# A change to a kernel

A Trainium2 kernel in raw Bass. Each change is traced through the code before it is run; then its result is given, and at the end why.

## The inputs

From the reference program:

~~~python
kernel_name = 'mk_prb_d4_jaxref_r8_775e81'
~~~

The reference program's inputs, by name, type and shape:

~~~text
L0_attn_inputs: float32 [16, 256, 128]
L0_attn_W_in: float32 [128, 512]
L0_attn_K_conv: float32 [4, 1, 256]
L0_attn_b_conv: float32 [256]
L0_attn_W_x: float32 [128, 96]
L0_attn_W_dt: float32 [64, 256]
L0_attn_b_dt: float32 [256]
L0_attn_A_log: float32 [256, 16]
L0_attn_D: float32 [256]
L0_attn_W_out: float32 [256, 128]
L0_attn_b_out: float32 [128]
L0_ffn_norm_weight: float32 [128]
L0_ffn_router_weight: float32 [16, 128]
L0_ffn_router_bias: float32 [16]
L0_ffn_fc1_weight: float32 [12, 512, 128]
L0_ffn_fc1_bias: float32 [12, 512]
L0_ffn_fc2_weight: float32 [12, 128, 512]
L0_ffn_fc2_bias: float32 [12, 128]
L0_ffn_constant_vectors: float32 [2, 128]
L1_attn_Wq: float32 [128, 128]
L1_attn_bq: float32 [128]
L1_attn_Wk: float32 [128, 128]
L1_attn_bk: float32 [128]
L1_attn_Wv: float32 [128, 128]
L1_attn_bv: float32 [128]
L1_attn_Wo: float32 [128, 128]
L1_attn_bo: float32 [128]
L1_ffn_w1: float32 [8, 352, 128]
L1_ffn_w2: float32 [8, 128, 352]
L1_ffn_w3: float32 [8, 352, 128]
L1_ffn_new_w1: float32 [1, 352, 128]
L1_ffn_new_w2: float32 [1, 128, 352]
L1_ffn_new_w3: float32 [1, 352, 128]
L1_ffn_gate_weight: float32 [8, 128]
L1_ffn_new_gate_weight: float32 [1, 128]
L1_ffn_gate_bias: float32 [1]
L2_attn_w_qkv: float32 [128, 384]
L2_attn_b_qkv: float32 [384]
L2_attn_a_q: float32 [8, 16]
L2_attn_b_q: float32 [16, 8]
L2_attn_a_v: float32 [8, 16]
L2_attn_b_v: float32 [16, 8]
L2_attn_w_proj: float32 [128, 128]
L2_attn_b_proj: float32 [128]
L2_ffn_ln_g: float32 [128]
L2_ffn_ln_b: float32 [128]
L2_ffn_attn_w: float32 [128, 128]
L2_ffn_attn_b: float32 [128]
L2_ffn_gate_w: float32 [128, 8]
L2_ffn_w1: float32 [8, 128, 512]
L2_ffn_b1: float32 [8, 512]
L2_ffn_w2: float32 [8, 512, 128]
L2_ffn_b2: float32 [8, 128]
L2_ffn_next_w: float32 [128, 128]
L2_ffn_next_b: float32 [128]
L3_attn_ln_g: float32 [128]
L3_attn_ln_b: float32 [128]
L3_attn_W_in: float32 [128, 640]
L3_attn_b_in: float32 [640]
L3_attn_W_out: float32 [256, 128]
L3_attn_b_out: float32 [128]
L3_attn_gamma_q: float32 [128]
L3_attn_beta_q: float32 [128]
L3_attn_gamma_k: float32 [128]
L3_attn_beta_k: float32 [128]
L3_ffn_wg: float32 [128, 8]
L3_ffn_w1: float32 [8, 128, 512]
L3_ffn_b1: float32 [8, 512]
L3_ffn_w2: float32 [8, 512, 128]
L3_ffn_b2: float32 [8, 128]
~~~

## The kernel

This version passes the check below. Parts that the changes do not touch are left out, as marked.

~~~python
from collections import namedtuple
from contextlib import ExitStack, contextmanager
import concourse.bass as bass
from concourse import mybir
F32 = mybir.dt.float32
BF16 = mybir.dt.bfloat16
I32 = mybir.dt.int32
ALU = mybir.AluOpType
ACT = mybir.ActivationFunctionType
AX_X = mybir.AxisListType.X
P = 128
D = 128
BATCH, T = 16, 256
N = BATCH * T
NT = N // P
# ... lines 16 to 25 left out
E1, H1 = 9, 352
H1_CUTS = [(0, 128), (128, 128), (256, 96)]
TILES1 = (2 * N + E1 * (P - 1)) // P
E2, F2 = 8, 512
EG = 256
E3, CAP3, F3 = 8, 640, 512
FC = F0 // P
class Names:
    pass
# ... lines 35 to 46 left out
def section(nc, title, *names):
    sems = [nc.alloc_semaphore(f"{title}_{n}") for n in names]
    with ExitStack() as ctx:
        def sb(name, shape, dt=F32):
            return ctx.enter_context(nc.sbuf_tensor(f"{title}_{name}", shape, dt))
        yield namedtuple("Section", names + ("sems", "sb"))(*sems, sems, sb)
    nc.clear_and_free_semaphores(sems)
    nc.all_engine_barrier()
def rows(ap):
    return ap.rearrange("p a b -> p (a b)")
def setup(nc, g, t, x_in):
    with section(nc, "setup", "filled", "consts") as s, nc.Block() as block:
        @block.sync
        def _(sp):
            n = NT // len(x_in)
            for i, arrived in enumerate(x_in):
                sp.dma_start(g.x[:, i * n:(i + 1) * n, :],
                             t["x"].rearrange("(t p) d -> p t d", p=P)[:, i * n:(i + 1) * n, :]).then_inc(arrived, 16)
        @block.gpsimd
        def _(pool):
            for b, v in ((g.ident, 0.0), (g.ident_b, 0.0), (g.ones_b, 1.0), (g.before, 0.0),
                         (g.ones_row, 1.0), (g.zeros, 0.0)):
                nc.gpsimd.memset(b[:], v).then_inc(s.filled, 1)
            pool.wait_ge(s.filled, 6)
            for b in (g.ident, g.ident_b):
                nc.gpsimd.affine_select(out=b[:], in_=b[:], compare_op=ALU.not_equal, fill=1.0, base=0,
                                        pattern=[[-1, P]], channel_multiplier=1).then_inc(s.consts, 1)
            nc.gpsimd.affine_select(out=g.before[:], in_=g.before[:], compare_op=ALU.is_ge, fill=1.0, base=0,
# ... lines 75 to 87 stand in the diff
        stats = s.sb("stats", [P, NT, 6])
        mv = g.mv
        std = s.sb("std", [P, NT])
        rstd = g.rstd
        inv = s.sb("inv", [P, NT])
        cols = s.sb("norm_cols", [P, 2])
        n_cols = 0
        second_row = second is not None and second.row is not None
        if second_row:
            wr = s.sb("norm_row", [P, D])
        if second:
# ... lines 99 to 104 stand in the diff
                nonlocal n_cols
                for c, col in enumerate((scale_col, bias_col)):
                    if col is not None:
                        sp.dma_start(cols[:, c:c + 1], col).then_inc(s.cols_in, 16)
                        n_cols += 16
                if router is not None:
                    sp.dma_start(W[:], router).then_inc(s.router_in, 16)
                if router_scale is not None:
# ... lines 113 to 127 stand in the diff
            def _(dve):
                if raw:
                    nc.vector.tensor_scalar(centre[:], g.ident[:], -1.0 / D, None, ALU.add).then_inc(s.centre_set, 1)
                for i in range(NT):
                    if arriving and i % (NT // len(arriving)) == 0:
                        dve.wait_ge(arriving[i * len(arriving) // NT], 16)
# ... lines 134 to 139 left out
                nc.vector.tensor_scalar(rstd[:], mv[:, :, 1], LN_EPS, None, ALU.add).then_inc(s.var_ready, 1)
                dve.wait_ge(s.std_ready, 1)
                step.step(nc.vector.reciprocal(inv[:], std[:]))
                step.step(nc.vector.tensor_tensor(rstd[:], rstd[:], inv[:], ALU.mult))
                step.step(nc.vector.tensor_tensor(rstd[:], rstd[:], inv[:], ALU.mult))
                step.step(nc.vector.tensor_scalar(rstd[:], rstd[:], -0.5, 1.5, ALU.mult, ALU.add))
                step.step(nc.vector.tensor_tensor(rstd[:], rstd[:], inv[:], ALU.mult))
                if n_cols:
                    dve.wait_ge(s.cols_in, n_cols)
                if second:
                    second_variance(nc, g, dve, s.r2_step, var2)
                if router_scale is not None:
                    dve.wait_ge(s.router_in, 32)
                    nc.vector.tensor_scalar(W[:], W[:], wc[:, 0:1], None, ALU.mult).then_inc(s.router_scaled, 1)
                for i in range(NT):
                    nc.vector.tensor_scalar(dst[:, i, :], src[:, i, :], mv[:, i, 0:1], rstd[:, i:i + 1],
                                            ALU.subtract, ALU.mult).then_inc(s.xn_ready, 1)
                if second:
                    second_root(nc, dve, s.r2_step, s.r2_sqrt, var2, std2, inv2, second.r2)
                if second_row:
                    dve.wait_ge(s.row_in, 16)
                    for i in range(NT):
                        if i % G == 0:
                            dve.wait_ge(s.turned, i // G + 1)
# ... lines 164 to 169 stand in the diff
                    pe.wait_ge(s.t_ready, b + 1)
                    for i in range(b * G, (b + 1) * G):
                        ins = nc.tensor.matmul(g.ps[:, LB, i * n_exp:(i + 1) * n_exp], dst_t[:, i * P:(i + 1) * P], W[:],
                                               start=True, stop=True)
                    ins.then_inc(s.logits_done, 1)
                if router_scale is not None:
                    pe.wait_ge(s.router_scaled, 1)
                elif router is not None and not raw:
                    pe.wait_ge(s.router_in, 16)
                turned_rows = src if raw else dst
                for i in range(NT):
                    b = i // G
                    if i % G == 0 and b >= LB:
                        pe.wait_ge(s.t_ready, b - LB + 1)
                    if not raw:
                        pe.wait_ge(s.xn_ready, i + 1)
                    ins = nc.tensor.transpose(g.ps[:, b % LB, (i % G) * P:(i % G + 1) * P], turned_rows[:, i, :], g.ident[:])
                    if i % G == G - 1:
                        ins.then_inc(s.turned, 1)
                        if raw and b == 1:
                            pe.wait_ge(s.router_in, 16)
                            pe.wait_ge(s.centre_set, 1)
                            nc.tensor.matmul(g.ps[:, LB - 1, 0:n_exp], centre[:], W[:], start=True,
                                             stop=True).then_inc(s.centred, 1)
                            pe.wait_ge(s.w_ready, 1)
                        if router is not None and b >= 2:
                            logits(b - 2)
                if router is not None:
# ... lines 198 to 203 stand in the diff
                    act.wait_ge(s.var_ready, 1)
                    nc.scalar.activation(std[:], rstd[:], ACT.Sqrt).then_inc(s.std_ready, 1)
# ... lines 206 to 213 stand in the diff
                    roots()
                if n_cols:
                    act.wait_ge(s.cols_in, n_cols)
                for b in range(NT // G):
                    if raw and b == 2:
                        act.wait_ge(s.centred, 1)
                        nc.scalar.copy(W[:], g.ps[:, LB - 1, 0:n_exp]).then_inc(s.w_ready, 1)
                    act.wait_ge(s.turned, b + 1)
                    to = dst_t[:, b * G * P:(b + 1) * G * P]
                    if scale_col is not None:
                        nc.scalar.activation(to, g.ps[:, b % LB, :], ACT.Identity, scale=cols[:, 0:1],
                                             bias=cols[:, 1:2]).then_inc(s.t_ready, 1)
                    else:
# ... lines 227 to 233 stand in the diff
    c.step(v.tensor_tensor(var[:], g.mv[:, :, 1], g.rstd[:], ALU.mult))
    c.step(v.tensor_tensor(var[:], var[:], g.rstd[:], ALU.mult))
    c.step(v.tensor_scalar(var[:], var[:], LN_EPS, None, ALU.add))
def second_root(nc, dve, step, root, var, std, inv, r2):
    c = Chain(dve, step, 3)
# ... lines 239 to 248 left out
def mamba_front(nc, g, t, u, gate_d, delta, bc3, r, disp, ybuf, scattered, f):
# ... lines 250 to 257 left out
    with section(nc, "front", *ROUTE, "xz_ready", "gate_ready", "gate_out0", "gate_out1", "act_done", "biased",
# ... lines 259 to 268 left out
        with ExitStack() as early:
            job = routing(nc, g, s, lambda name, shape, dt=F32: early.enter_context(
                nc.sbuf_tensor(f"route0_{name}", shape, dt)), t, "route0", E0, 2, CAP0, FIRST_MLP0, r, banks=(4, 5),
                scale=r.r2[:])
# ... lines 273 to 284 left out
        with nc.Block() as block:
            @block.sync
            def _(sp):
                for dst, src in ((w_dt_in, "m_w_dt_in"), (w_bc, "m_w_bc"), (w_dt, "m_w_dt"), (b_dt, "m_b_dt")):
                    sp.dma_start(dst[:], t[src]).then_inc(s.delta_in, 16)
                sp.dma_start(b_out[:], t["m_b_out"].to_broadcast([P, D])).then_inc(s.b_out_in, 16)
                for dst, src in ((f.a_neg, "m_a_log"), (f.d_col, "m_d"), (f.w_out, "m_w_out")):
                    sp.dma_start(dst[:], t[src]).then_inc(f.scan_in, 16)
                for i in range(2):
                    sp.dma_start(ybuf[NEAR + i:NEAR + i + 1, :], t["f0_const"][1 - i:2 - i, :]).then_inc(s.near_in, 16)
                sp.dma_start(ybuf[NEAR + 2:NEAR + 2 + N, :].rearrange("(t p) d -> p t d", p=P),
                             g.xn[:]).then_inc(s.near_in, 16)
                sp.dma_start(ybuf[NEAR + 2 + N:NEAR + 3 + N, :], g.zeros[0:1, 0:D]).then_inc(s.near_in, 16)
                for b in range(BATCH):
                    sp.wait_ge(s.gate_ready, b + 1)
                    sp.dma_start(gate_d[:, :, b * T:(b + 1) * T], gate[:, b % 2]).then_inc(gate_out[b % 2], 16)
                for p in range(2):
                    sp.wait_ge(gate_out[p], BATCH // 2 * 16)
                sp.wait_ge(s.near_in, 64)
            @block.gpsimd
            def _(pool):
                job.gpsimd(pool)
                pool.wait_ge(s.r_placed, 1)
                scatter(nc, pool, scattered, g.xn, disp, r, 2)
            @block.tensor
            def _(pe):
                def chunk(ch):
                    x = g.xn_t[:, cols(ch)]
# ... lines 313 to 332 left out
                for b in range(BATCH):
# ... lines 334 to 342 left out
                    for c in range(DC):
                        for i, (k, shift) in enumerate(SHIFTS):
                            lo, hi = max(0, -shift), T - max(0, shift)
                            nc.tensor.matmul(g.ps[:, 2 * p, c * T + lo:c * T + hi], f.wk[:, k, c * P:(c + 1) * P],
                                             g.xn_t[:, at + lo + shift:at + hi + shift], start=(i == 0),
                                             stop=(i == len(SHIFTS) - 1))
                    for c in range(DC):
                        ins = nc.tensor.matmul(g.ps[:, 2 * p + 1, c * T:(c + 1) * T],
                                               f.w[:, DI + c * P:DI + (c + 1) * P],
                                               g.xn_t[:, at:at + T], start=True, stop=True)
# ... lines 353 to 360 left out
            def _(act):
                def high(ch):
                    act.wait_ge(s.dt_ready, ch + 1)
                    nc.scalar.copy(bc3[:, cols(ch)], g.ps[0:KBC, bc_bank(ch), :]).then_inc(s.high_done, 1)
                def lower(ch):
                    act.wait_ge(s.rem_done, ch + 1)
                    nc.scalar.copy(bc3[0:2 * W, cols(ch)], rem[0:2 * W, ch % 2]).then_inc(s.copied, 1)
# ... lines 368 to 370 left out
                def exponent(ch):
                    act.wait_ge(s.abs_done, ch + 1)
                    nc.scalar.activation(e[:, :, cols(ch)], e[:, :, cols(ch)], ACT.Exp,
                                         scale=-1.0).then_inc(s.exp_done, 1)
# ... lines 375 to 417 left out
                nc.scalar.activation(f.a_neg[:], f.a_neg[:], ACT.Exp).then_inc(s.neg_a, 1)
                logarithm(NCH - 1)
            @block.vector
            def _(dve):
# ... lines 422 to 475 left out
def mamba_scan(nc, g, t, u, gate_d, delta, bc3, sel, disp, ybuf, r, scattered, f):
# ... lines 477 to 486 left out
    GRP, SLOTS = 4, 4
# ... lines 488 to 491 left out
    with section(nc, "scan", *names, "skip_made", "skip_used", "zeroed", "du_ready", "b_ready", "b_copied", "bu_made",
# ... lines 493 to 510 left out
        gathered = s.sems[:NGRP]
# ... lines 512 to 527 left out
        with nc.Block() as block:
            @block.sync
            def _(sp):
# ... lines 531 to 538 left out
                def load_tokens(e):
                    if e >= 2:
                        sp.wait_ge(s.turned, e - 1)
# ... lines 542 to 567 left out
            def _(pool):
# ... lines 569 to 611 left out
            def _(pe):
# ... lines 613 to 657 left out
                def expert(q, part):
# ... lines 659 to 687 left out
                    if e is not None and part == 1:
# ... lines 689 to 694 left out
                        ins.then_inc(s.turned, 1)
# ... lines 696 to 718 left out
            def _(act):
# ... lines 720 to 730 left out
                def copy_b(q):
# ... lines 732 to 736 left out
                    nc.scalar.copy(rows(b_sb[:, q % 2]), g.ps[:, BO, :]).then_inc(s.b_copied, 1)
                def take_out(b):
                    act.wait_ge(s.o_ready, b + 1)
                    nc.scalar.copy(rows(g.x[:, b * QT:(b + 1) * QT, :]), g.ps[:, BO, 0:QT * D]).then_inc(s.o_taken, 1)
                def expert(q):
                    e = phase(q, A_TURN)
                    if e is not None:
                        act.wait_ge(s.turned, e + 1)
                        if e >= 1:
                            act.wait_ge(s.h_ready, e * FC)
                        nc.scalar.copy(ext[:], g.ps[:, E0_BANK, :]).then_inc(s.xt_ready, 1)
# ... lines 748 to 757 left out
                def weigh(j, k):
# ... lines 759 to 763 left out
                    for i in range(GRP):
                        ins = nc.scalar.activation(g.ps[:, weighted_bank[k], i * D:(i + 1) * D],
                                                   gb[:, j % SLOTS, k, i, :], ACT.Copy,
                                                   scale=r.w[:, k, j * GRP + i:j * GRP + i + 1])
# ... lines 768 to 790 left out
            def _(dve):
# ... lines 792 to 844 left out
def scatter(nc, pool, done, src, disp, r, top, tiles=range(NT)):
# ... lines 846 to 850 left out
ROUTE = ("r_in", "r_iota", "r_step", "r_shift", "r_exp", "r_chosen", "r_pos", "r_placed", "r_done")
def routing(nc, g, s, sb, t, title, n_exp, top, cap, first, r, banks=(1, 2), scale=None):
    E, K = n_exp, top
    LB, (POS, TOT) = 7, banks
# ... lines 855 to 887 left out
    def sync(sp):
        if title == "route1":
            sp.dma_start(bias[:], t["f1_gate_b"].to_broadcast([P, E])).then_inc(s.r_in, 16)
    def tensor(pe):
        pe.wait_ge(s.r_chosen, 1)
        ch = chosen[:].rearrange("p t e -> p (t e)")
        nc.tensor.matmul(g.ps[:, POS, 0:NT * E], g.before[:], ch, start=True, stop=True)
        nc.tensor.matmul(g.ps[:, TOT, 0:NT * E], g.ones_b[:], ch, start=True, stop=True).then_inc(s.r_pos, 1)
    def scalar(act):
        act.wait_ge(s.r_shift, 1)
        if title == "route0":
            nc.scalar.activation(val[:, 0, :], sm[:], ACT.Tanh, scale=0.5)
            nc.scalar.activation(val[:, 1, :], sm[:], ACT.Tanh, scale=-0.5).then_inc(s.r_exp, 1)
        else:
            nc.scalar.activation(p[:], lg[:], ACT.Sigmoid if title == "route1" else ACT.Exp
                                 ).then_inc(s.r_exp, 1)
    def vector(dve):
        vector_choice(dve)
        vector_place(dve)
    choice_steps = 0
    def vector_choice(dve):
# ... lines 909 to 920 left out
        lps = g.ps[:, LB, 0:NT * E].rearrange("p (t e) -> p t e", e=E)
        if scale is not None:
            c.step(v.tensor_tensor(lg[:], lps, per_token(scale), ALU.mult))
# ... lines 924 to 926 left out
        if biased:
            c.step(v.tensor_tensor(p[:] if title == "route0" else lg[:], lps, per_expert(bias[:]), ALU.add))
        if title == "route3":
            c.step(v.tensor_reduce(mx[:], lg[:], AX_X, ALU.max))
            c.step(v.tensor_tensor(lg[:], lg[:], per_token(mx[:]), ALU.subtract))
        if title != "route0":
            dve.sem_inc(s.r_shift, 1)
            dve.wait_ge(s.r_exp, 1)
        if title == "route3":
# ... lines 936 to 947 left out
        if title == "route0":
# ... lines 949 to 956 left out
    def vector_place(dve):
# ... lines 958 to 965 left out
        if cap is None:
# ... lines 967 to 980 left out
        if cap is None:
# ... lines 982 to 987 left out
        else:
            c.step(v.tensor_scalar(keep[:], slot[:], float(cap), None, ALU.is_lt))
            c.step(v.scalar_tensor_tensor(out=slot[:], in0=rm[:], scalar=-float(cap), in1=slot[:],
                                          op0=ALU.mult, op1=ALU.add))
            c.step(v.tensor_scalar(slot[:], slot[:], float((E - first) * cap), None, ALU.add))
            kept = keep
            if first:
                kept = far
                c.step(v.scalar_tensor_tensor(out=far[:], in0=rm[:], scalar=float(E - first), in1=keep[:],
# ... lines 997 to 1001 left out
            if first:
# ... lines 1003 to 1005 left out
                c.step(v.scalar_tensor_tensor(out=scat[:], in0=rm[:], scalar=float((E - first) * cap - (E - first + 1)),
# ... lines 1007 to 1009 left out
                c.step(v.scalar_tensor_tensor(out=scat[:], in0=rm[:], scalar=float(E - first + 1), in1=scat[:],
# ... lines 1011 to 1014 left out
            if title == "route0":
# ... lines 1016 to 1027 left out
    def gpsimd(pool):
        nc.gpsimd.iota(rev[:], pattern=[[-1, E]], base=E, channel_multiplier=0,
                       allow_small_or_imprecise_dtypes=True).then_inc(s.r_iota, 1)
        nc.gpsimd.iota(jot[:], pattern=[[1, TILES1]], base=0, channel_multiplier=0,
                       allow_small_or_imprecise_dtypes=True).then_inc(s.r_iota, 1)
        nc.gpsimd.iota(token[:], pattern=[[P, NT]], base=0, channel_multiplier=1,
                       allow_small_or_imprecise_dtypes=True).then_inc(s.r_iota, 1)
    job = Names()
# ... lines 1036 to 1069 stand in the diff
    xin = sb("xin", [P, 2, D])
    xt = sb("xt", [P, 2, P])
    a = sb("a", [P, 2, H1])
    h = sb("h", [P, 2, H1])
    ht = sb("ht", [P, 2, NH, P])
    yo = sb("yo", [P, 2, D])
    x_in, stored = (s.x_in0, s.x_in1), (s.stored0, s.stored1)
    def load_tokens(sp, j):
        sp.dma_start(xin[:, j % 2, :], disp[j * P:(j + 1) * P, :]).then_inc(x_in[j % 2], 16)
# ... lines 1079 to 1082 left out
    def sync(sp):
        for j in range(2, NJ):
            sp.wait_ge(s.turned, j - 1)
            load_tokens(sp, j)
    def tensor(pe):
        pe.wait_ge(r.weights_in, 32)
        expert = {}
        def load_expert(j):
            if j < NJ:
                expert[j] = pe.value_load(r.tile_e[0:1, j:j + 1], min_val=0, max_val=E1 - 1)
        def transpose(j):
            if j >= NJ:
                return
            pe.wait_ge(x_in[j % 2], (j // 2 + 1) * 16)
            if j >= 4:
                pe.wait_ge(s.y_out, j - 3)
            nc.tensor.transpose(g.ps[:, 4 * (j % 2), 0:P], xin[:, j % 2, :], g.ident[:]).then_inc(s.turned, 1)
# ... lines 1100 to 1110 left out
        def turn_hidden(j):
# ... lines 1112 to 1115 left out
            for c, (lo, n) in enumerate(H1_CUTS):
                ins = nc.tensor.transpose(g.ps[0:n, 4 * p + 3, c * P:(c + 1) * P], h[:, p, lo:lo + n], g.ident[:])
# ... lines 1118 to 1143 left out
    def scalar(act):
        nc.scalar.preload_act_table(ACT.Silu)
        def silu(j):
            if j >= NJ:
                return
            act.wait_ge(s.ab_ready, j + 1)
            if j >= 2:
                act.wait_ge(s.h_ready, j - 1)
            nc.scalar.activation(a[:, j % 2, :], g.ps[:, 4 * (j % 2) + 1, 0:H1], ACT.Silu).then_inc(s.a_ready, 1)
        silu(0)
        for j in range(NJ):
            silu(j + 1)
            act.wait_ge(s.ht_turned, j + 1)
            if j >= 2:
                act.wait_ge(s.y_ready, j - 1)
            p, n = j % 2, H1_CUTS[-1][1]
            nc.scalar.copy(ht[:, p, 0:2, :], g.ps[:, 4 * p + 3, 0:2 * P].rearrange("p (c t) -> p c t", c=2))
            nc.scalar.copy(ht[0:n, p, 2, :], g.ps[0:n, 4 * p + 3, 2 * P:3 * P]).then_inc(s.ht_ready, 1)
    def vector(dve):
        def take(j):
            if j >= NJ:
                return
            dve.wait_ge(s.turned, j + 1)
# ... lines 1167 to 1192 left out
    def gpsimd(pool):
        for j in range(NJ):
            pool.wait_ge(s.y_out, j + 1)
            pool.dma_start(ybuf[j * P:(j + 1) * P, :], yo[:, j % 2, :]).then_inc(stored[j % 2], 16)
        for p in range(2):
            pool.wait_ge(stored[p], len(range(p, NJ, 2)) * 16)
    job = Names()
    job.sync, job.tensor, job.scalar, job.vector, job.gpsimd = sync, tensor, scalar, vector, gpsimd
    job.first_tokens = first_tokens
    return job
def layer1(nc, g, t, m_out):
    with ExitStack() as c:
        r = Names()
# ... lines 1206 to 1209 left out
        disp = nc.dram_tensor("disp1", (TILES1 * P, D), F32, kind="Internal").ap()
# ... lines 1211 to 1213 left out
        m = c.enter_context(section(nc, "moe1", "scattered", "weights_in"))
        r.scattered, r.weights_in = m.scattered, m.weights_in
        w13 = c.enter_context(nc.sbuf_tensor("grouped_w13", [P, E1, 2 * H1], F32))
        w2 = c.enter_context(nc.sbuf_tensor("grouped_w2", [P, E1, len(H1_CUTS) * D], F32))
        def weights(sp):
            sp.dma_start(w13[:], t["f1_w13"]).then_inc(r.weights_in, 16)
            sp.dma_start(w2[:], t["f1_w2"]).then_inc(r.weights_in, 16)
        def prologue(loads, fill):
            with section(nc, "mixes", "mix_in0", "mix_in1") as mixes:
                k = lora_buffers(mixes.sb)
                def prefetch(sp):
                    lora_loads(sp, t, k, mixes.sems)
                    loads(sp)
                def pool_job(pool, rows_done):
# ... lines 1228 to 1236 stand in the diff
def layer3(nc, g, t, out):
    with ExitStack() as c:
        r = Names()
        r.rows_i = c.enter_context(nc.sbuf_tensor("rows3", [P, 1, NT], I32))
        r.scat_i = c.enter_context(nc.sbuf_tensor("places3", [P, 1, NT], I32))
        r.w = c.enter_context(nc.sbuf_tensor("w3", [P, 1, NT], F32))
        disp = nc.dram_tensor("disp3", (E3 * CAP3, D), F32, kind="Internal").ap()
        ybuf = nc.dram_tensor("ybuf3", (E3 * CAP3, D), F32, kind="Internal").ap()
        r.r2 = c.enter_context(nc.sbuf_tensor("factor3", [P, NT], F32))
        r.row = None
        gated_and_experts(nc, g, t, out, disp, ybuf, r)
def gated_and_experts(nc, g, t, out, disp, ybuf, r):
# ... lines 1249 to 1251 left out
    NC = E3 * len(CUTS)
# ... lines 1253 to 1255 left out
    GRP = 4
# ... lines 1257 to 1260 left out
    with section(nc, "gau", *ROUTE, *names, "w_in", "xs_ready", "turned", "xt_ready",
# ... lines 1262 to 1275 left out
        ex_in, ew_in, stored = (s.ex_in0, s.ex_in1), (s.ew_in0, s.ew_in1), (s.stored0, s.stored1)
        def weights(sp):
            for dst, src in ((ln_g, t["a3_g"]), (ln_b, t["a3_b"]), (w, t["a3_w"]), (bu, t["a3_bu"]),
                             (bz, t["a3_bz"]), (bv, t["a3_bv"].to_broadcast([P, EG])), (qk, t["a3_qk"]),
                             (wo, t["a3_wo"]), (bo, t["a3_bo"].to_broadcast([P, D]))):
# ... lines 1281 to 1287 stand in the diff
        xt = s.sb("xt", [P, 4, T])
        zt = s.sb("zt", [P, T])
        ut = s.sb("ut", [P, 2, EC, T])
        vb = s.sb("vb", [P, 2, QT, EG])
# ... lines 1292 to 1302 left out
        gathered = s.sems[len(ROUTE):len(ROUTE) + NGRP]
# ... lines 1304 to 1313 left out
        with nc.Block() as block:
            @block.sync
            def _(sp):
# ... lines 1317 to 1319 left out
                def load_tokens(e):
                    if e >= 2:
                        sp.wait_ge(s.e_turned, 2 * e - 2)
                    sp.dma_start(exin[:, e % 2], disp[e * CAP3:(e + 1) * CAP3, :].rearrange("(t p) d -> p t d", p=P)
# ... lines 1324 to 1332 left out
                for c in range(NC):
                    if c % 2 == 1 and c // 2 + 2 < E3:
                        load_tokens(c // 2 + 2)
                    store_result(c)
                    if c % 2 == 1 and c // 2 + 2 < E3:
# ... lines 1338 to 1345 left out
            @block.gpsimd
            def _(pool):
                job.gpsimd(pool)
                pool.wait_ge(s.r_placed, 1)
                for i in range(NT):
                    pool.indirect_dma_start(disp, bass.IndirectOffsetOnAxis(ap=r.scat_i[:, 0, i:i + 1], axis=0),
                                            g.xn[:, i, :], None, bounds_check=disp.shape[0] - 1,
                                            oob_is_err=False).then_inc(s.scattered, 16)
                for p in range(2):
                    pool.wait_ge(stored[p], NC // 2 * 16)
                for i in range(NT):
                    pool.indirect_dma_start(gb[:, i, :], None, ybuf,
                                            bass.IndirectOffsetOnAxis(ap=r.rows_i[:, 0, i:i + 1], axis=0),
                                            bounds_check=ybuf.shape[0] - 1,
                                            oob_is_err=False).then_inc(gathered[i // GRP], 16)
            @block.tensor
            def _(pe):
                pe.wait_ge(s.w_in, 144)
                def turn(b):
# ... lines 1365 to 1370 left out
                    for i in range(QT):
                        ins = nc.tensor.transpose(g.ps[:, turn_bank(b), i * P:(i + 1) * P], xs[:, b % 4, i, :], g.ident[:])
                    ins.then_inc(s.turned, 1)
# ... lines 1374 to 1490 left out
            def _(act):
                def scaled_rows(b):
                    if b >= BATCH:
                        return
                    if b >= 4:
                        act.wait_ge(s.turned, b - 3)
                    for i in range(QT):
                        tile = b * QT + i
                        ins = nc.scalar.activation(xs[:, b % 4, i, :], g.xn[:, tile, :], ACT.Copy,
                                                   scale=r2[:, tile:tile + 1])
                    ins.then_inc(s.xs_ready, 1)
                def take_turned(b):
                    if b >= BATCH:
                        return
                    act.wait_ge(s.turned, b + 1)
# ... lines 1506 to 1566 left out
            def _(dve):
# ... lines 1568 to 1587 left out
                def residual(b):
                    xs_b = g.x[:, b * QT:(b + 1) * QT, :]
                    vv.tensor_tensor(xs_b, xs_b, g.xn[:, b * QT:(b + 1) * QT, :], ALU.add).then_inc(s.x_step, 1)
# ... lines 1591 to 1662 left out
def projections(nc, g, s, sb, w, b, q_parts, k_parts, early_load):
# ... lines 1664 to 1670 left out
    def sync(sp):
        for ch in range(NCH):
            sp.wait_ge(s.p_low, ch + 1)
            for m, out in ((0, q_parts), (1, k_parts)):
                sp.dma_start(out[:, :, ch * CH:(ch + 1) * CH].rearrange("a r t -> r a t"),
                             parts[:, ch % PB, 3 * m:3 * m + 3]).then_inc(stored[ch % PB], 16)
            if ch == EARLY:
                sp.wait_ge(stored[0], 32)
            if EARLY <= ch < EARLY + 4:
                early_load(sp, (ch - EARLY) // 2, (ch - EARLY) % 2)
# ... lines 1681 to 1685 left out
    def tensor(pe):
        pe.wait_ge(s.p_w_in, 64)
        for ch in range(NCH):
            if ch >= 2:
                pe.wait_ge(s.p_yq, ch - 1)
                pe.wait_ge(s.p_yk, ch - 1)
            for m in range(2):
                ins = nc.tensor.matmul(g.ps[:, 2 * (ch % 2) + m, :], w[:, m, :], g.xn_t[:, ch * CH:(ch + 1) * CH],
                                       start=True, stop=True)
            ins.then_inc(s.p_mm, 1)
        pe.wait_ge(s.p_yq, NCH)
        pe.wait_ge(s.p_yk, NCH)
# ... lines 1698 to 1724 left out
    def scalar(act):
        act.wait_ge(s.p_w_in, 64)
        def take(ch):
            act.wait_ge(s.p_mm, ch + 1)
            if ch >= 2:
                act.wait_ge(s.p_rem, ch - 1)
            nc.scalar.activation(y[:, ch % 2, 1, :], g.ps[:, 2 * (ch % 2) + 1, :], ACT.Identity,
                                 bias=b[:, 1:2]).then_inc(s.p_yk, 1)
        def high(ch):
            act.wait_ge(s.p_yq, ch + 1)
            act.wait_ge(s.p_yk, ch + 1)
            if ch >= PB:
                act.wait_ge(stored[ch % PB], ch // PB * 32)
            nc.scalar.copy(parts[:, ch % PB, 0:6:5], y[:, ch % 2]).then_inc(s.p_high, 1)
        def middle(ch):
            act.wait_ge(s.p_rem, ch + 1)
            nc.scalar.copy(parts[:, ch % PB, 1:5:3], rem[:, ch % 2]).then_inc(s.p_mid, 1)
        take(0)
        high(0)
        for ch in range(NCH):
            if ch + 1 < NCH:
                take(ch + 1)
                high(ch + 1)
            middle(ch)
    job = Names()
    job.sync, job.tensor, job.vector, job.scalar = sync, tensor, vector, scalar
    job.chunk_stored, job.all_stored = chunk_stored, all_stored
    return job
def attention(nc, g, title, prologue, project, wv, bv, wo, bo, q_parts, k_parts, causal, scale, moe=None, disp=None,
# ... lines 1754 to 1769 left out
    GRP = 4
# ... lines 1771 to 1779 left out
    with section(nc, title, *names, *PROJECT, "w_in", "filled", "ones_set", "consts", "biased", "qk_in0", "qk_in1", "qk_in2", "qk_in3",
# ... lines 1781 to 1797 left out
        gathered = s.sems[:NGRP]
        p_w = s.sb("p_w", [P, 2, D])
        p_b = s.sb("p_b", [P, 2])
        def weights(sp):
# ... lines 1802 to 1804 left out
            for dst, src in ((bo_s, bo), (wv_s, wv), (wo_s, wo), (bv_s, bv)):
                sp.dma_start(dst[:], src).then_inc(s.w_in, 16)
# ... lines 1807 to 1877 left out
        def top(eng, b):
# ... lines 1879 to 1882 left out
        with nc.Block() as block:
            @block.sync
            def _(sp):
                def load(b):
                    if b % 2 == 0:
                        parts.chunk_stored(sp, b // 2)
                    for half in range(2):
                        load_half(sp, b, half)
                parts.sync(sp)
                load(2)
                for b in range(BATCH - 1):
                    top(sp, b + 1)
                    if b == 0:
                        load(3)
                    if b == 1 and dense:
                        job.weights(sp)
                    if b + BUFS < BATCH:
                        sp.wait_ge(s.s_ready, (b + 1) * PAIRS)
                        load(b + BUFS)
                    if moe and (b + 2) * PAIRS == MID:
                        job.first_tokens(sp)
                    if (moe or dense) and (b + 1) * PAIRS == MID:
                        job.sync(sp)
            @block.gpsimd
            def _(pool):
                if dense:
                    pool.wait_ge(s.p_low, NCH)
                    for i in range(0, NT, 2):
                        nc.gpsimd.tensor_tensor(g.x[:, i:i + 2, :], g.x[:, i:i + 2, :],
                                                bo_s[:, None, :].to_broadcast([P, 2, D]), ALU.add).then_inc(s.biased, 1)
                    job.gpsimd(pool)
                if moe:
                    scatter(nc, pool, r.scattered, g.xn, disp, r, 2)
                    job.gpsimd(pool)
                    for n in range(2 * NT):
                        i, k = divmod(n, 2)
                        pool.wait_ge(s.s_ready, fetch_step(n))
                        pool.indirect_dma_start(gathered_rows[k][:, i, :], None, ybuf,
                                                bass.IndirectOffsetOnAxis(ap=r.rows_i[:, k, i:i + 1], axis=0),
                                                bounds_check=ybuf.shape[0] - 1,
                                                oob_is_err=False).then_inc(gathered[i // GRP], 16)
            @block.tensor
            def _(pe):
# ... lines 1926 to 2061 left out
            def _(act):
# ... lines 2063 to 2066 left out
                def exponent(i):
# ... lines 2068 to 2071 left out
                    nc.scalar.activation(pr[:, i % RING], g.ps[:, at:at + 2, 0:W], ACT.Exp,
                                         scale=scale).then_inc(s.p_ready, 1)
                def take_outputs(gi):
                    act.wait_ge(s.pv_done, gi + 1)
                    nc.scalar.copy(ot[:, gi // NG % 2, gi % NG, :], g.ps[:, O_BANK, 0:T]).then_inc(s.o_taken, 1)
                for step in steps:
# ... lines 2078 to 2080 left out
                    if (moe or dense) and step == MID:
                        job.scalar(act)
                        nc.scalar.preload_act_table(ACT.Exp)
                    if 0 <= step < NP:
                        exponent(step)
                    if b >= 1 and j == BACK:
                        act.wait_ge(s.back_turned, b)
                        nc.scalar.copy(on_t[:], g.ps[:, MISC, 0:T]).then_inc(s.back_done, 1)
                    if 0 <= b + 1 < BATCH and j == TURN:
# ... lines 2090 to 2092 left out
                        nc.scalar.copy(mt[:, (b + 1) % 2, :], g.ps[0:4 * PAIRS, MISC, 0:T]).then_inc(s.mt_ready, 1)
                        if b == -1:
                            top(act, 0)
                            parts.all_stored(act)
            @block.vector
            def _(dve):
# ... lines 2099 to 2186 left out
def lora_buffers(sb):
    k = Names()
    k.a = sb("lora_a", [P, 2, 2, P])
    k.bb = sb("lora_b", [P, 2, 2, P])
# ... lines 2191 to 2194 left out
def lora_loads(sp, t, k, in_done):
    for i, (m, wt, b) in enumerate(LORA_PARTS):
        for dst, src in ((k.a[:, i], m + "_a"), (k.bb[:, i], m + "_b"), (k.eye[:, i, :], m + "_eye"),
                         (k.w[:, i, :], wt), (k.bi[:, i:i + 1], b)):
            sp.dma_start(dst, t[src]).then_inc(in_done[i], 16)
# ... lines 2200 to 2216 stand in the diff
            if i == 0:
                ins = nc.tensor.matmul(g.ps[:, B_BANK, 0:1], mix[:, 0, :], bi[:, 0:1], start=True, stop=True)
            else:
                ins = nc.tensor.matmul(g.ps[:, B_BANK, P:2 * P], bi[:, 1:2].to_broadcast([P, P]), mix[:, 1, :],
                                       start=True, stop=True)
# ... lines 2222 to 2229 stand in the diff
        nc.vector.tensor_copy(out.wq[:], g.ps[:, QW, 0:P]).then_inc(s.m_taken, 1)
        nc.vector.tensor_copy(out.bq[:], g.ps[:, B_BANK, 0:1]).then_inc(s.m_taken, 1)
        nc.vector.tensor_copy(out.wv[:], g.ps[:, VW, 0:P]).then_inc(s.m_taken, 1)
# ... lines 2233 to 2239 stand in the diff
    kp = nc.dram_tensor("k2_parts", (3, D, N), BF16, kind="Internal").ap()
    def prologue(loads, fill):
        normalise(nc, g, "norm2", g.x, g.xn, g.xn_t, prefetch=loads, pool_job=lambda pool, rows_done: fill(pool))
    attention(nc, g, "att2", prologue, (m.wq[:], m.bq[:], t["a2_wk"], t["a2_bk"]), m.wv[:], m.bv[:], t["a2_wo"],
              t["a2_bo"].to_broadcast([P, D]), qp, kp, False, HD ** -0.5,
              dense=lambda s, sb: dense_experts(nc, g, s, sb, t))
def dense_experts(nc, g, s, sb, t):
# ... lines 2247 to 2276 left out
    def weights(sp):
        for dst, src in ((ln_g, t["f2_g"]), (ln_b, t["f2_b"]), (aw, t["f2_aw"]), (nw, t["f2_nw"]), (ab, t["f2_ab"]),
                         (nb, t["f2_nb"].to_broadcast([P, D]))):
            sp.dma_start(dst[:], src).then_inc(s.fc_in, 16)
        load_weights(sp, 0)
        load_weights(sp, 1)
    def sync(sp):
        for e in range(2, E2):
            sp.wait_ge(s.f_yt, e - 1)
            load_weights(sp, e)
# ... lines 2287 to 2293 left out
    def gpsimd(pool):
        pool.wait_ge(s.f_r2, 8)
        for e in range(E2):
            for i, tile in enumerate(tiles(e)):
                ins = nc.gpsimd.tensor_scalar(xs[:, e, i, :], g.xn[:, tile, :], r2[:, tile:tile + 1], None, ALU.mult)
            ins.then_inc(s.f_xs, 1)
    def tensor(pe):
        pe.wait_ge(s.fc_in, 96)
        def turn(e):
# ... lines 2303 to 2307 left out
            for i in range(CT):
                ins = nc.tensor.transpose(g.ps[:, T_BANK, i * P:(i + 1) * P], xs[:, e, i, :], g.ident[:])
# ... lines 2310 to 2390 left out
    def vector(dve):
        v = nc.vector
        def residual(e):
# ... lines 2394 to 2398 left out
            v.scalar_tensor_tensor(out=xa[:, e % 2].rearrange("p (m t) -> p m t", m=MB),
                                   in0=g.ps[:, A_BANK, :].rearrange("p (m t) -> p m t", m=MB), scalar=ab[:, 0:1],
                                   in1=run_of(g.xn_t[:], e), op0=ALU.add, op1=ALU.add).then_inc(s.f_xa, 1)
# ... lines 2402 to 2430 left out
    job = Names()
    job.weights, job.sync, job.gpsimd, job.tensor, job.scalar, job.vector = weights, sync, gpsimd, tensor, scalar, vector
    job.root, job.variance, job.factor = root, variance, factor
    return job
def layer0(nc, g, t, x_in):
    with ExitStack() as l:
        n = (E0 - FIRST_MLP0) * CAP0
        disp = nc.dram_tensor("disp0", (n, D), F32, kind="Internal").ap()
# ... lines 2439 to 2449 left out
        r.r2 = l.enter_context(nc.sbuf_tensor("factor0", [P, NT], F32))
# ... lines 2451 to 2458 left out
        with ExitStack() as c:
# ... lines 2460 to 2462 left out
            def weights(sp):
# ... lines 2464 to 2467 left out
            def pool_job(pool, done):
# ... lines 2469 to 2473 left out
            normalise(nc, g, "norm0", g.x, g.xn, g.xn_t, arriving=x_in, router=t["f0_router"], n_exp=E0,
                      router_scale=t["f0_norm_col"], disp=disp, prefetch=weights, pool_job=pool_job,
                      second=r)
            mamba_front(nc, g, t, u, gate_d, delta, bc3, r, disp, ybuf, m.scattered, f)
        mamba_scan(nc, g, t, u, gate_d, delta, bc3, sel, disp, ybuf, r, m.scattered, f)
def program(nc, t, out):
    with ExitStack() as ctx:
        def sb(name, shape, dt=F32):
            return ctx.enter_context(nc.sbuf_tensor(name, shape, dt))
        g = Names()
        g.ps = ctx.enter_context(nc.psum_tensor("banks", [P, 8, 512], F32))
        g.x = sb("x_tok", [P, NT, D])
        g.xn = sb("xn_tok", [P, NT, D])
        g.xn_t = sb("xn_t", [P, N])
        g.ident = sb("ident", [P, P])
        g.ident_b = sb("ident_b", [P, P], BF16)
        g.ones_b = sb("ones_b", [P, P], BF16)
        g.before = sb("before", [P, P], BF16)
# ... lines 2492 to 2494 left out
        g.rstd = sb("norm_rstd", [P, NT])
        m = Names()
        m.wq, m.wv, m.bq, m.bv = sb("wq2", [P, D]), sb("wv2", [P, D]), sb("bq2", [P, 1]), sb("bv2", [P, D])
        with section(nc, "load", "x_in0", "x_in1", "x_in2", "x_in3") as s:
            setup(nc, g, t, s.sems)
            layer0(nc, g, t, s.sems)
# ... lines 2501 to 2503 left out
def layouts(i):
# ... lines 2505 to 2522 left out
    def pack(w1, b1, w2, b2):
        w1, b1, w2, b2 = (np.asarray(a) for a in (w1, b1, w2, b2))
        e, _, f = w1.shape
# ... lines 2526 to 2593 left out
~~~

## The check

Each version is built for the chip and then run in the instruction-level simulator with its race detector on. The run must end, and the outputs must be finite and agree with the reference within bounds. A version can fail by a data race, a semaphore race, a deadlock, NaN or inf, wrong values, a read of memory that it has not written, or a refusal by the build. The simulator fills memory that was never written with NaN and refuses most reads of bytes that still belong to an earlier tile. The race detector takes semaphore waits and drains, with what follows from them, as order. Queue order serves between TensorE's matmuls and transposes, except in the row-tile case below; on another engine it does not order a compute instruction's write after an earlier compute instruction's read, whatever the distance. It also counts as data races, when nothing orders them, two engines on one PSUM bank and 32-partition quadrant, reads included; two matmuls from different row tiles of one tiling mode into one bank and quadrant; and two Pool instructions in which different Q7 cores both read or both write the same 16 partitions, the cores being counted from each operand's start partition. A wait on an engine's compute instruction covers its earlier compute instructions. Most reads of SBUF or PSUM bytes last written under another tensor's name are refused, padding included.

## Change 1, to the kernel above

~~~diff
--- before.py
+++ after.py
@@ -75,13 +75,14 @@
                                     pattern=[[-1, P]], channel_multiplier=1).then_inc(s.consts, 1)
             pool.wait_ge(s.consts, 3)
 def normalise(nc, g, title, src, dst, dst_t, scale_col=None, bias_col=None, pool_job=None,
-              router=None, n_exp=0, disp=None, arriving=(), router_scale=None, prefetch=None, second=None, raw=False):
+              router=None, n_exp=0, disp=None, arriving=(), router_scale=None, prefetch=None, second=None, raw=False,
+              table=None, beside=None):
     G = 4
     LB = 7
     RAW_ROOTS = 2
     with section(nc, title, "cols_in", "stats_done", "aggr_done", "var_ready", "std_ready", "rstd_step", "xn_ready",
                  "turned", "t_ready", "job_done", "router_in", "router_scaled", "zeroed", "logits_done", "row_in", "r2_step",
-                 "r2_sqrt", "xr_ready", "centre_set", "centred", "w_ready") as s:
+                 "r2_sqrt", "xr_ready", "centre_set", "centred", "w_ready", *ROUTE, *MIX) as s:
         W = s.sb("router", [P, max(n_exp, 1)])
         wc = s.sb("router_scale", [P, 1])
         centre = s.sb("centre", [P, P]) if raw else None
@@ -99,6 +100,10 @@
             var2 = s.sb("var2", [P, NT])
             std2 = s.sb("std2", [P, NT])
             inv2 = s.sb("inv2", [P, NT])
+        job = beside(s, s.sb) if beside else None
+        groups = 2 * NT // G if beside else NT // G
+        def row_bank(b):
+            return 1 + b % (LB - 1)
         with nc.Block() as block:
             @block.sync
             def _(sp):
@@ -113,15 +118,22 @@
                     sp.dma_start(wc[:], router_scale).then_inc(s.router_in, 16)
                 if second_row:
                     sp.dma_start(wr[:], second.row).then_inc(s.row_in, 16)
+                if job:
+                    job.sync(sp)
                 if prefetch:
                     prefetch(sp)
                 if disp is not None:
                     rep = disp.shape[0] * D // P // 512
                     sp.dma_start(disp.rearrange("(p r) d -> p (r d)", p=P).rearrange("p (r c) -> p r c", c=512),
                                  g.zeros[:, None, :].to_broadcast([P, rep, 512])).then_inc(s.zeroed, 16)
+                if job:
+                    job.later_loads(sp)
+                if disp is not None:
                     sp.wait_ge(s.zeroed, 16)
             @block.gpsimd
             def _(pool):
+                if job:
+                    job.gpsimd(pool)
                 if pool_job:
                     pool_job(pool, s.xn_ready)
             @block.vector
@@ -164,6 +176,9 @@
                         nc.vector.scalar_tensor_tensor(out=dst[:, i, :], in0=dst[:, i, :], scalar=second.r2[:, i:i + 1],
                                                        in1=wr[:], op0=ALU.mult, op1=ALU.mult).then_inc(s.xr_ready, 1)
                     dve.wait_ge(s.xr_ready, NT)
+                if job:
+                    dve.wait_ge(s.logits_done, NT // G)
+                    job.vector(dve)
             @block.tensor
             def _(pe):
                 def logits(b):
@@ -198,6 +213,18 @@
                     logits(NT // G - 2)
                     logits(NT // G - 1)
                     pe.wait_ge(s.logits_done, NT // G)
+                if job:
+                    job.products(pe)
+                    for i in range(NT):
+                        if i % G == 0:
+                            pe.wait_ge(s.t_ready, NT // G + max(0, i // G - LB + 2))
+                        pe.wait_ge(s.xn_ready, i + 1)
+                        ins = nc.tensor.transpose(g.ps[:, row_bank(i // G), (i % G) * P:(i % G + 1) * P], dst[:, i, :],
+                                                  g.ident[:])
+                        if i % G == G - 1:
+                            ins.then_inc(s.turned, 1)
+                    pe.wait_ge(s.t_ready, groups)
+                    job.tensor(pe)
             @block.scalar
             def _(act):
                 def roots():
@@ -206,8 +233,8 @@
                     if second:
                         act.wait_ge(s.r2_step, 3)
                         nc.scalar.activation(std2[:], var2[:], ACT.Sqrt).then_inc(s.r2_sqrt, 1)
-                    if second and not second_row:
-                        nc.scalar.preload_act_table(ACT.Exp)
+                    if table is not None:
+                        nc.scalar.preload_act_table(table)
                 if raw:
                     nc.scalar.preload_act_table(ACT.Sqrt)
                 else:
@@ -227,7 +254,14 @@
                         nc.scalar.copy(to, g.ps[:, b % LB, :]).then_inc(s.t_ready, 1)
                     if raw and b == RAW_ROOTS:
                         roots()
-                act.wait_ge(s.t_ready, NT // G)
+                if job:
+                    job.scalar(act)
+                    for b in range(NT // G):
+                        act.wait_ge(s.turned, NT // G + b + 1)
+                        act.wait_ge(s.logits_done, b + 1)
+                        nc.scalar.copy(dst_t[:, b * G * P:(b + 1) * G * P],
+                                       g.ps[:, row_bank(b), :]).then_inc(s.t_ready, 1)
+                act.wait_ge(s.t_ready, groups)
 def second_variance(nc, g, dve, step, var):
     c = Chain(dve, step)
     v = nc.vector
@@ -1036,34 +1070,21 @@
     job.sync, job.tensor, job.scalar, job.vector, job.gpsimd = sync, tensor, scalar, vector, gpsimd
     job.vector_choice, job.vector_place = vector_choice, vector_place
     return job
-def route(nc, g, t, title, n_exp, top, cap, first, r, mixes=None, prefetch=None):
-    with section(nc, title, *ROUTE, *MIX) as s:
-        job = routing(nc, g, s, s.sb, t, title, n_exp, top, cap, first, r)
-        mix = mixes(s, s.sb) if mixes else None
-        with nc.Block() as block:
-            @block.sync
-            def _(sp):
-                job.sync(sp)
-                if prefetch:
-                    prefetch(sp)
-            @block.tensor
-            def _(pe):
-                if mix:
-                    mix.tensor(pe)
-                job.tensor(pe)
-            @block.scalar
-            def _(act):
-                job.scalar(act)
-            @block.vector
-            def _(dve):
-                if mix:
-                    mix.first(dve)
-                job.vector(dve)
-                if mix:
-                    mix.last(dve)
-            @block.gpsimd
-            def _(pool):
-                job.gpsimd(pool)
+def route_and_mix(nc, g, s, sb, t, r, k, in_done, m_out, later_loads):
+    job = routing(nc, g, s, sb, t, "route1", E1, 2, None, 0, r, scale=g.rstd[:])
+    mix = lora_mix(nc, g, s, sb, k, in_done, m_out)
+    def tensor(pe):
+        job.tensor(pe)
+        mix.tensor(pe)
+    def vector(dve):
+        job.vector_choice(dve)
+        mix.first(dve)
+        job.vector_place(dve)
+        mix.last(dve)
+    both = Names()
+    both.sync, both.scalar, both.gpsimd = job.sync, job.scalar, job.gpsimd
+    both.tensor, both.vector, both.products, both.later_loads = tensor, vector, mix.products, later_loads
+    return both
 def grouped(nc, g, s, sb, disp, ybuf, r, w13, w2):
     NJ = TILES1
     NH = len(H1_CUTS)
@@ -1228,9 +1249,8 @@
                     pool.wait_ge(rows_done, NT)
                     fill(pool)
                 normalise(nc, g, "norm1", g.x, g.xn, g.xn_t, router=t["f1_gate"], n_exp=E1, disp=disp, prefetch=prefetch,
-                          pool_job=pool_job)
-                route(nc, g, t, "route1", E1, 2, None, 0, r,
-                      mixes=lambda s, sb: lora_mix(nc, g, s, sb, k, mixes.sems, m_out), prefetch=weights)
+                          pool_job=pool_job, raw=True, table=ACT.Sigmoid,
+                          beside=lambda s, sb: route_and_mix(nc, g, s, sb, t, r, k, mixes.sems, m_out, weights))
         attention(nc, g, "att1", prologue, (t["a1_wq"], t["a1_bq"], t["a1_wk"], t["a1_bk"]), t["a1_wv"],
                   t["a1_bv"].to_broadcast([P, D]), t["a1_wo"], t["a1_bo"].to_broadcast([P, D]), qp, kp, True, HD ** -0.5,
                   lambda s, sb: grouped(nc, g, s, sb, disp, ybuf, r, w13, w2), disp, ybuf, r)
@@ -1281,7 +1301,8 @@
                 sp.dma_start(dst[:], src).then_inc(s.w_in, 16)
             for e in range(2):
                 sp.dma_start(ew[:, e], t["f3_packed"][e]).then_inc(ew_in[e], 16)
-        normalise(nc, g, "norm3", g.x, g.xn, g.xn_t, router=t["f3_gate"], n_exp=E3, disp=disp, prefetch=weights, second=r, raw=True)
+        normalise(nc, g, "norm3", g.x, g.xn, g.xn_t, router=t["f3_gate"], n_exp=E3, disp=disp, prefetch=weights, second=r, raw=True,
+                  table=ACT.Exp)
         job = routing(nc, g, s, s.sb, t, "route3", E3, 1, CAP3, 0, r, banks=(H_BANK, TY_BANK), scale=g.rstd[:])
         r2 = r.r2
         xs = s.sb("xs", [P, 4, QT, D])
@@ -2200,17 +2221,18 @@
 MIX = ("m_product", "m_mixed", "m_both", "m_taken")
 def lora_mix(nc, g, s, sb, k, in_done, out):
     LORA_SCALE = 2.0
-    Q, V, QW, VW, B_BANK = 0, 3, 4, 6, 5
+    Q, QW, VW, B_BANK = 0, 4, 6, 5
     a, bb, eye, w, bi = k.a, k.bb, k.eye, k.w, k.bi
     mix = sb("mix", [P, 2, P])
-    products, weights = (Q, V), (QW, VW)
-    def tensor(pe):
+    weights = (QW, VW)
+    def product(pe):
         for i in range(2):
             pe.wait_ge(in_done[i], 80)
             for c in range(2):
-                ins = nc.tensor.matmul(g.ps[:, products[i], 0:P], a[:, i, c, :], bb[:, i, c, :], start=(c == 0),
+                ins = nc.tensor.matmul(g.ps[:, Q, i * P:(i + 1) * P], a[:, i, c, :], bb[:, i, c, :], start=(c == 0),
                                        stop=(c == 1))
             ins.then_inc(s.m_product, 1)
+    def tensor(pe):
         for i in range(2):
             pe.wait_ge(s.m_mixed, i + 1)
             nc.tensor.matmul(g.ps[:, weights[i], 0:P], w[:, i, :], mix[:, i, :], start=True, stop=True)
@@ -2222,8 +2244,8 @@
             ins.then_inc(s.m_both, 1)
     def first(dve):
         for i in range(2):
-            dve.wait_ge(s.m_product, i + 1)
-            nc.vector.scalar_tensor_tensor(out=mix[:, i, :], in0=g.ps[:, products[i], 0:P], scalar=LORA_SCALE,
+            dve.wait_ge(s.m_product, 2)
+            nc.vector.scalar_tensor_tensor(out=mix[:, i, :], in0=g.ps[:, Q, i * P:(i + 1) * P], scalar=LORA_SCALE,
                                            in1=eye[:, i, :], op0=ALU.mult, op1=ALU.add).then_inc(s.m_mixed, 1)
     def last(dve):
         dve.wait_ge(s.m_both, 2)
@@ -2233,7 +2255,7 @@
         nc.vector.tensor_copy(out.bv[:], g.ps[:, B_BANK, P:2 * P]).then_inc(s.m_taken, 1)
         dve.wait_ge(s.m_taken, 4)
     job = Names()
-    job.tensor, job.first, job.last = tensor, first, last
+    job.products, job.tensor, job.first, job.last = product, tensor, first, last
     return job
 def attn2(nc, g, t, m):
     qp = nc.dram_tensor("q2_parts", (3, D, N), BF16, kind="Internal").ap()
~~~

### Trace

1. The hunks in order.
- `normalise` signature: adds `table`, `beside`. Its section gains `*ROUTE, *MIX`, 13 semaphores on top of 22.
- Before the Block: `job = beside(...)`, `groups` is 16 or 8, `row_bank(b) = 1 + b % 6`.
- SP: `job.sync`, prefetch, zero fill, `later_loads`, then the `zeroed` wait. Pool: `job.gpsimd` first.
- DVE tail: waits `logits_done` 8, then `job.vector`.
- PE tail: `products` (bank 0), second transposes of `dst` (banks 1 to 6), a `t_ready` wait, `job.tensor`.
- ACT: preload by `table`; `job.scalar`; eight copies into `dst_t`; final wait on `groups`.
- `route` is replaced by `route_and_mix`, with `scale=g.rstd[:]`.
- layer1 uses `raw=True, table=ACT.Sigmoid`; norm3 gets `table=ACT.Exp`.
- `lora_mix`: both products go to bank 0, columns 0:128 and 128:256; `tensor` is split.

2. Raw phase of norm1. NT = 32, G = 4, so there are 8 groups. Group b of `g.x` goes to bank b % 7: groups 0 and 7 use bank 0, group 1 uses bank 1, group 6 uses bank 6. After group 1, PE waits `router_in` 16 and `centre_set` 1, multiplies `centre` by `W` into bank 6 and waits `w_ready`. ACT at b = 2 waits `centred` and copies to `W`. PE blocks there until ACT passes groups 0 and 1, whose `turned` counts have been raised. There is no cycle. Group 6 enters bank 6 after `w_ready`, so ACT's read is over.

3. Roots without `second`. At b = 2 ACT runs `roots()`: it waits `var_ready`, which DVE raises after statistics on `g.x` and nothing from PE. The `second` branch is skipped. Sigmoid is preloaded after Sqrt. For norm3, `second` is present with `r.row = None`, so the old condition preloaded Exp and `table=ACT.Exp` does the same. For norm0 the old condition depends on `r.row`, set in unseen lines; a table preload changes time rather than values.

4. Are raw logits right? `centre` is I − 1/D, so the product is (x − mean)·W, and multiplying by rstd gives the old logits. Columns reach 32·9 = 288, inside bank 7. `routing` computes `lg = lps * per_token(scale)`. The biased line then adds `bias` to `lps`, not to `lg`. Is the scale lost? Lines 924 to 926 sit exactly between and are left out, so whether they rebind `lps` is not visible; no fault can be taken from them. Each DVE step reads at most one PSUM tensor, as that engine requires.

5. Products in bank 0. Its last earlier use is raw group 7. `logits(7)` waits `t_ready` 8, raised by ACT's copy out of bank 0, and PE waits on `logits_done` 8 as well. Product i = 1 has `start=True` in the bank where product 0 sits. The Trainium skill's PSUM page says that such a matmul clears the bank's bits and not its data; product 0 has already finished both accumulations, so its sum stays. DVE now waits `m_product` 2 for both reads, so it does not read bank 0 while PE writes columns 128:256. PE never writes bank 0 again in this section.

6. Second transposes. The wait is `NT // G + max(0, i // G - LB + 2)`: b = 0 gives 8, b = 5 gives 8, b = 6 gives 9, b = 7 gives 10. Groups 0 to 5 use banks 1 to 6, all emptied by count 8. Group 6 returns to bank 1, whose group 0 copy raises 9; group 7 returns to bank 2, whose copy raises 10. Bank 7 is not touched, so DVE's logits read has no rival. Each transpose also waits `xn_ready` i + 1 for its row tile.

7. ACT's second copies. Group 0 waits `turned` 9, group 3 waits 12, group 7 waits 16; PE raises 8 raw and then 8 more. Can `dst_t` be overwritten while logits read it? `act.wait_ge(s.logits_done, b + 1)` covers that read. The first ACT write of those columns precedes the logits through `t_ready`, so the two writes are ordered through PE.

8. A cycle among engines? PE at group 6 needs `t_ready` 9, so ACT must leave `job.scalar`, which waits `r_shift`. DVE raises that in `vector_choice` after its 32 normalised tiles and `logits_done` 8, which PE passed before. DVE then waits `r_exp` from ACT. Pool's iotas come before `rows_done`, so `r_iota` does not depend on DVE. `bias` is loaded by `job.sync` ahead of the other prefetches. DVE continues to `mix.first`, which needs only `m_product` 2. PE later needs `r_chosen` and `m_mixed`, raised before `vector_place` waits `r_pos`. The chain ends.

9. Routing and mix banks. `banks=(1, 2)` are written after `pe.wait_ge(s.t_ready, groups)` = 16, when ACT has left PSUM. `mix.tensor` then writes banks 4, 6 and 5 while DVE may read 1 and 2: different banks. Its reads of `mix` follow `m_mixed`. `mix.last` waits `m_both` 2 and ends with `m_taken` 4.

10. Loads. `a`, `bb`, `eye`, `w`, `bi` each have one DMA per part: 5·16 = 80, as waited. DVE's `eye` read follows through `m_product`. The grouped weights now load earlier into `w13` and `w2`, allocated before the attention section, and `weights_in` 32 is still awaited by the grouped job. The removed Block took a barrier between `g.rstd`, logits and routing: rstd is produced by awaited chain steps on DVE, logits by the new `logits_done` wait.

11. Semaphore clears at the end: `turned` 16 and `t_ready` 16 are awaited by ACT, `logits_done` 8 by DVE and PE, `zeroed` by SP, `m_taken` by DVE. `vector_place` keeps its own ending. Increments by one engine's compute instructions keep the counts of `turned`, `t_ready`, `logits_done` and `m_taken` unambiguous.

12. Space and names. Routing buffers now live beside norm1's: `centre` 512 bytes, `stats` 768, two NT vectors 256 and small ones, about 1.6 KiB of growth. The total cannot be formed from the printed lines. `ROUTE` and `MIX` repeat no field of the section, and 35 semaphores are prefixed per title. Whether a left-out routing buffer name collides with `std` or `inv` is not visible. No remaining printed call uses `route`.

13. Weighing. The riskiest new accesses are the reuse of banks 1 and 2 and the rewrite of `dst_t`; they are closed by the 9/10 counts on `t_ready`, the wait for 16, and `logits_done` b + 1. The residual risk lies in unseen lines: the rebinding of `lps` and the SBUF total. The version is expected to pass.

Verdict before the run: it passes the check (chance of passing: 82 in 100).

### Result

The version passed the check. It also gave the right result on a Trainium2 chip.

## Why change 1 passed

A near version failed with a data race:

~~~text
PsumBankConflict: PSUM bank conflict (core 0): DVE READ(banks) and the earlier PE WRITE(banks) both use PSUM bank 0, partitions 0-31, and nothing orders them: the earlier instruction is PE instruction #1799 and engine DVE is only synchronized with PE instructions through #1797.
Prior Instruction I-8443 :  PE Matmult out=[dt.float32@banks_set+128:[[4096, 128], [1, 128]]] in=[dt.float32@mixes_lora_b_set+384:[[512, 128], [1, 128]], dt.float32@mixes_lora_a_set+384:[[512, 128], [1, 128]]] start_tensor_calc=False stop_tensor_calc=True tile_size=(128, 128) tile_position=(0, 0)  update:S[norm1_m_product]++1
[cut]
~~~

From that version to this one:

~~~diff
--- before.py
+++ after.py
@@ -2245,5 +2245,5 @@
     def first(dve):
         for i in range(2):
-            dve.wait_ge(s.m_product, i + 1)
+            dve.wait_ge(s.m_product, 2)
             nc.vector.scalar_tensor_tensor(out=mix[:, i, :], in0=g.ps[:, Q, i * P:(i + 1) * P], scalar=LORA_SCALE,
                                            in1=eye[:, i, :], op0=ALU.mult, op1=ALU.add).then_inc(s.m_mixed, 1)
~~~

The risky place is PSUM bank 0. The change puts both LoRA products there, in `g.ps[:, Q, i * P:(i + 1) * P]` with `Q` = 0, so DVE could read columns 0:128 while PE still writes columns 128:256. `dve.wait_ge(s.m_product, 2)` keeps it right: both products are finished before either read.

The near version waited `i + 1`. At i = 0 DVE needed only `m_product` 1. The message names PE instruction #1799, writing at `banks_set+128` with `start_tensor_calc=False` and the `norm1_m_product` increment: the second matmul of product 1. DVE was synchronised only through #1797, likely the last matmul of product 0. The message names only `DVE READ(banks)`; the reader is likely the first `scalar_tensor_tensor` in `first`. In the kernel before the change the same `i + 1` wait was safe, because `Q, V` were banks 0 and 3.

The deciding rule is that two engines may not be on one PSUM bank and 32-partition quadrant unordered, even at disjoint columns. It stands in the check and the message, and the Trainium skill's page on PSUM, the Partial Sum Buffer, reports the collision as measured on trn2. The near version was not run on a chip.

After that, bank 0 gets no further PE write in this section: the second transposes use banks 1 to 6, the routing and mix matmuls 1, 2, 4, 5 and 6.

The trace in hindsight. Step 5 decided it: it says the wait for 2 keeps DVE from reading bank 0 "while PE writes columns 128:256", which is the near version's fault. Step 13 ranked banks 1 and 2 and `dst_t` as riskier; their counts 9, 10 and 16 recount correctly.

Steps 1 and 12 are false in a count. Step 1 says "13 semaphores on top of 22", but the old list has 21 names. Step 12 says "35 semaphores", but 21 + 13 is 34.

Step 4 left the scale open because the lines between are left out, and step 12 left the SBUF total and buffer names open; the pass settles these for the simulator, and the chip run gave the right result. Step 8's order of `r_chosen` before `r_pos` rested on left-out lines.

To carry over. When a change packs results from separate PSUM banks into one bank, check that each read by another engine is ordered against every write to that bank and 32-partition quadrant, not only against the writes of the columns it reads.
